# A change to a kernel

A Trainium2 kernel in raw Bass for eight cores. Each change is traced through the code before it is run; then its result is given, and at the end why.

## The inputs

From the reference program:

~~~python
kernel_name = 'mk_seq_preln_d1_jaxref_1024_8058e7'
def setup_inputs(seed: int = 0):
    np.random.seed(seed)
    _w = jnp.asarray
    def _L0_attn_setup():
        import jax, jax.numpy as jnp
        import numpy as np
        import math
        HIDDEN = 1024
        HEADS = 16
        HEAD_DIM = HIDDEN // HEADS
        NUM_FEATURES = 64
        B, N = (4, 4096)
        def _feature_map(x, rf):
            proj = jnp.einsum('bhnd,fd->bhnf', x, rf) / jnp.sqrt(jnp.float32(NUM_FEATURES))
            norm = jnp.linalg.norm(x, axis=-1, keepdims=True)
            return jnp.exp(proj - norm)
        key = jax.random.key(seed)
        ks = jax.random.split(key, 5)
        x = jax.random.normal(ks[0], (B, N, HIDDEN), dtype=jnp.float32)
        w_qkv = jax.random.normal(ks[1], (3 * HIDDEN, HIDDEN), dtype=jnp.float32) / math.sqrt(HIDDEN)
        w_out = jax.random.normal(ks[2], (HIDDEN, HIDDEN), dtype=jnp.float32) / math.sqrt(HIDDEN)
        b_out = jnp.zeros((HIDDEN,), dtype=jnp.float32)
        random_features = jax.random.normal(ks[3], (NUM_FEATURES, HEAD_DIM), dtype=jnp.float32)
        return {'x': x, 'w_qkv': w_qkv, 'w_out': w_out, 'b_out': b_out, 'random_features': random_features}
    _L0_attn_in = _L0_attn_setup()
    def _L0_ffn_setup():
        import jax, jax.numpy as jnp
        import numpy as np
        HIDDEN = 1024
        INTER = 4096
        key = jax.random.key(seed)
        k1, k2, k3, k4, k5 = jax.random.split(key, 5)
        hidden_states = jax.random.normal(k1, (4, 2048, HIDDEN), dtype=jnp.float32)
        W1 = jax.random.normal(k2, (HIDDEN, INTER), dtype=jnp.float32) * (1.0 / np.sqrt(HIDDEN))
        b1 = jax.random.normal(k3, (INTER,), dtype=jnp.float32) * 0.02
        W2 = jax.random.normal(k4, (INTER, HIDDEN), dtype=jnp.float32) * (1.0 / np.sqrt(INTER))
        b2 = jax.random.normal(k5, (HIDDEN,), dtype=jnp.float32) * 0.02
        return {'hidden_states': hidden_states, 'W1': W1, 'b1': b1, 'W2': W2, 'b2': b2}
    _L0_ffn_in = _L0_ffn_setup()
    _d = {
        "L0_attn_x": _L0_attn_in["x"],
        "L0_attn_w_qkv": _L0_attn_in["w_qkv"],
        "L0_attn_w_out": _L0_attn_in["w_out"],
        "L0_attn_b_out": _L0_attn_in["b_out"],
        "L0_attn_random_features": _L0_attn_in["random_features"],
        "L0_ffn_W1": _L0_ffn_in["W1"],
        "L0_ffn_b1": _L0_ffn_in["b1"],
        "L0_ffn_W2": _L0_ffn_in["W2"],
        "L0_ffn_b2": _L0_ffn_in["b2"],
    }
    _x0 = _d["L0_attn_x"]
    _d["L0_attn_x"] = jax.random.normal(jax.random.fold_in(jax.random.key(seed), 1), (8, 2048, 1024), dtype=_x0.dtype)
    del _x0
    return _d
~~~

## The kernel

This version passes the check below. Parts that the changes do not touch are left out, as marked.

~~~python
import math
import numpy as np
from contextlib import ExitStack
import concourse.bass as bass
import concourse.mybir as mybir
from concourse.bass_utils import run_bass_kernel_spmd
F32 = mybir.dt.float32
BF16 = mybir.dt.bfloat16
AF = mybir.ActivationFunctionType
OP = mybir.AluOpType
NCORES = 8
D = 1024
T = 2048
INTER = 4096
C1 = 512
NC1 = T // C1
TH = 1024
NTH = T // TH
NG = 8
GI = INTER // NG
PE_SEMS = ("pe_sum", "pe_ssq", "pe_k", "pe_v", "pe_nk", "pe_kp", "pe_kv", "pe_ks", "pe_q", "pe_nq",
           "pe_qp", "pe_den", "pe_ex", "pe_m", "pe_out", "pe_f1", "pe_f2", "pe_st",
           "pe_avg", "pe_avq")
ACT_SEMS = ("act_mean", "act_lnv", "act_rstd", "act_k", "act_v", "act_nk", "act_nk2", "act_kp",
            "act_q", "act_qt", "act_e1", "act_e2", "act_e3", "act_sc", "act_kvb", "act_rr",
            "act_xb", "act_l2m", "act_l2v", "act_l2r", "act_h", "act_hi",
            "act_msq", "act_l2s", "act_l2q", "act_rl")
DVE_SEMS = ("dve_init", "dve_zero", "dve_xsq", "dve_msq", "dve_var", "dve_sub", "dve_u", "dve_ksq",
            "dve_kpre", "dve_kvs", "dve_ssb", "dve_qsq", "dve_den", "dve_qn", "dve_m",
            "dve_x2", "dve_l2q", "dve_l2v", "dve_l2s", "dve_u2", "dve_acc", "dve_o", "dve_lo")
DMA_SEMS = ("d_bias", "d_x0a", "d_x0b", "d_wka", "d_wkb", "d_obk", "d_obq", "d_rf", "d_wva", "d_wvb", "d_x1", "d_x2",
            "d_x3", "d_expf", "d_wq", "d_wo", "d_xr0", "d_xr1", "d_xr2", "d_xr3", "d_w1a", "d_w1b",
            "d_w2a", "d_w2b", "d_o0", "d_o1", "d_o2")
def build_nc():
    nc = bass.Bass("TRN2", target_bir_lowering=False)
    xT = nc.dram_tensor("xT", [D, T], F32, kind="ExternalInput").ap()
    wqkvT = nc.dram_tensor("wqkvT", [D, 3 * D], F32, kind="ExternalInput").ap()
    woutT = nc.dram_tensor("woutT", [D, D], F32, kind="ExternalInput").ap()
    w1 = nc.dram_tensor("w1", [D, INTER], F32, kind="ExternalInput").ap()
    w2 = nc.dram_tensor("w2", [INTER, D], F32, kind="ExternalInput").ap()
    rf2 = nc.dram_tensor("rf2", [128, 128], F32, kind="ExternalInput").ap()
    obk = nc.dram_tensor("obk", [128, 128], F32, kind="ExternalInput").ap()
    expf_h = nc.dram_tensor("expf", [128, 1024], F32, kind="ExternalInput").ap()
    obq_h = nc.dram_tensor("obq", [128, 64], F32, kind="ExternalInput").ap()
    bout_h = nc.dram_tensor("bout", [128, 8], F32, kind="ExternalInput").ap()
    b1_h = nc.dram_tensor("b1", [128, 32], F32, kind="ExternalInput").ap()
    b2_h = nc.dram_tensor("b2", [128, 8], F32, kind="ExternalInput").ap()
    outT = nc.dram_tensor("outT", [D, T], F32, kind="ExternalOutput").ap()
    xT_r = xT.rearrange("(dc p) t -> p dc t", p=128)
    wqkvT_r = wqkvT.rearrange("(dc p) o -> p dc o", p=128)
    woutT_r = woutT.rearrange("(dc p) o -> p dc o", p=128)
    w1_r = w1.rearrange("(dc p) i -> p dc i", p=128)
    w2_r = w2.rearrange("(ic p) o -> p ic o", p=128)
    outT_r = outT.rearrange("(j p) t -> p j t", p=128)
    with ExitStack() as es:
        S = {n: es.enter_context(nc.semaphore(n))
             for n in PE_SEMS + ACT_SEMS + DVE_SEMS + DMA_SEMS}
        def sbuf(n, sh, dt, stack=es):
            return stack.enter_context(nc.sbuf_tensor(n, sh, dt))
        cst = sbuf("cst", [128, 8], F32)
        bout = sbuf("bout_sb", [128, 8], F32)
        b1s = sbuf("b1_sb", [128, 32], F32)
        b2s = sbuf("b2_sb", [128, 8], F32)
        rf2b = sbuf("rf2_bf", [128, 128], BF16)
        obkb = sbuf("obk_bf", [128, 128], BF16)
        ones = sbuf("ones_bf", [128, 128], BF16)
# ... lines 67 to 73 left out
        kvb = sbuf("KV_bf", [128, 1024], BF16)
        ssb = sbuf("s_sb", [128, 8], F32)
        scols = sbuf("s_cols", [128, 256], BF16)
        nrmk = sbuf("nrmk", [128, 64], F32)
        nrmk2 = sbuf("nrmk2", [128, 64], F32)
        Mt = [sbuf(f"Mt{i}", [128, C1], BF16) for i in range(2)]
        Rt = [sbuf(f"Rt{i}", [128, C1], BF16) for i in range(2)]
        Vt = sbuf("Vt", [128, C1], F32)
        msq = sbuf("msq", [128, C1], F32)
# ... lines 83 to 86 left out
        U = sbuf("u", [128, 8 * T], BF16)
        qt = sbuf("qt_sb", [128, 8 * T], BF16)
        wqb = sbuf("wq_bf", [128, 8 * D], BF16)
        h_sb = wqb
# ... lines 91 to 102 left out
        x2 = sbuf("x2_sb", [128, 8 * T], F32)
# ... lines 104 to 108 left out
        ostg = [sbuf(f"ostg{i}", [128, TH], F32) for i in range(3)]
        PA = es.enter_context(nc.psum_tensor("PA", [128, 1024], F32))
        PB = es.enter_context(nc.psum_tensor("PB", [128, 1024], F32))
        PC = es.enter_context(nc.psum_tensor("PC", [128, 1024], F32))
        PD = es.enter_context(nc.psum_tensor("PD", [128, 1024], F32))
        def half(ps, k):
            return ps[:, 512 * k:512 * k + 512]
        A0, A1 = half(PA, 0), half(PA, 1)
        B0, B1 = half(PB, 0), half(PB, 1)
        K0, K1 = half(PC, 0), half(PC, 1)
        D0, D1 = half(PD, 0), half(PD, 1)
        BIG = [A0, A1]
        PROJ = [K0, K1]
        EXP = [B0, B1]
        def out_bank(c, j):
            return [A0, A1][j % 2] if c == 0 else [A0, A1, K0, K1][j % 4]
        W1g = [qt[:, 0:4096], qt[:, 4096:8192]]
        W2g = [qt[:, 8192:12288], qt[:, 12288:16384]]
        def cols8(ap):
            return ap.rearrange("p (j t) -> p j t", j=8)
        def piece(buf, c, k, n=1):
            return buf[:, c * 4096 + k * C1:c * 4096 + (k + n) * C1]
        def blk(buf, k, n=1):
            return buf[:, k * C1:(k + n) * C1]
        def u_done(c):
            return 8 + 2 * c
        def value_part(c, k):
            return (k % 4, k // 4) if c == 0 else (k // 2, k % 2)
        N_TABLE = 15
        N_INIT = 23
        def pe_prog(t):
            def mm(out, lhsT, rhs, k, n):
                return t.matmul(out, lhsT, rhs, start=k == 0, stop=k == n - 1)
            def ln1_first():
                t.wait_ge(S["dve_init"], N_INIT)
                for dc in range(8):
                    if dc % 4 == 0:
                        t.wait_ge(S["d_x0a" if dc == 0 else "d_x0b"], 16)
                    i = mm(D0, ones[:], blk(xst[0], dc), dc, 8)
                i.then_inc(S["pe_sum"], 1)
                for dc in range(8):
                    if dc % 4 == 0:
                        t.wait_ge(S["dve_xsq"], 1 + dc // 4)
                    i = mm(D1, ones[:], piece(U, 0, dc), dc, 8)
                i.then_inc(S["pe_ssq"], 1)
            def sums(x, x2):
                for i, src in enumerate((x, x2)):
                    for k in range(8):
                        a, g = divmod(k, 4)
                        m = t.matmul(D0[32 * g:32 * g + 32, :], sel[i][:], src(k),
                                     start=i == 0 and a == 0, stop=i == 1 and a == 1)
                return m
            def averages(n):
                t.wait_ge(S["act_hi"], n)
                t.wait_ge(S["dve_lo"], n)
                for i, bank in enumerate((D0, D1)):
                    t.matmul(bank, avg[i][:], part[0][:], start=True, stop=False)
                    m = t.matmul(bank, avg[i][:], part[1][:], start=False, stop=True)
                    m.then_inc(S["pe_avg" if i == 0 else "pe_avq"], 1)
            def ln1_sums(c):
                t.wait_ge(S[f"d_x{c}"], 16)
                t.wait_ge(S["act_mean"], c)
                t.wait_ge(S["act_nk"], 1 if c < 3 else 2)
                t.wait_ge(S["dve_xsq"], 2 * c + 2)
                sums(lambda k: blk(xst[c % 2], k), lambda k: piece(U, c, k)).then_inc(S["pe_st"], 1)
            def ln1_averages(c):
                t.wait_ge(S["dve_var"], c)
                if c > 1:
                    t.wait_ge(S["dve_ssb"], c - 1)
                averages(c)
            def key_group(c, j):
                n = 8 * c + j
                if n == 0:
                    t.wait_ge(S["d_wka"], 16)
                elif n == 4:
                    t.wait_ge(S["d_wkb"], 16)
                if n >= 2:
                    t.wait_ge(S["act_k"], n - 1)
                for dc in range(8):
                    if j == 0:
                        if c == 0:
                            t.wait_ge(S["dve_u"], dc + 1)
                        elif dc % 4 == 0:
                            t.wait_ge(S["dve_u"], u_done(c) - 1 + dc // 4)
                    i = mm(BIG[j % 2], wkb[:, dc * D + j * 128:dc * D + (j + 1) * 128],
                           piece(U, c, dc), dc, 8)
                i.then_inc(S["pe_k"], 1)
            def value_group(c, k):
                n = 8 * c + k
                s4, r = value_part(c, k)
                if n == 0:
                    t.wait_ge(S["d_wva"], 16)
                elif n == 4:
                    t.wait_ge(S["d_wvb"], 16)
                if k >= 2:
                    t.wait_ge(S["act_v"], n - 1)
                elif c > 0:
                    t.wait_ge(S["dve_kvs"], c)
                for dc in range(8):
                    i = mm(EXP[k % 2],
                           U[:, c * 4096 + dc * C1 + s4 * 128:c * 4096 + dc * C1 + (s4 + 1) * 128],
                           wvb[:, dc * D + r * 512:dc * D + (r + 1) * 512], dc, 8)
                i.then_inc(S["pe_v"], 1)
            def key_norms(c):
                if c == 0:
                    t.wait_ge(S["d_obk"], 16)
                t.wait_ge(S["dve_ksq"], 8 * c + 8)
                t.wait_ge(S["act_mean"], min(c + 2, NC1) if c > 0 else 1)
                if c > 0:
                    t.wait_ge(S["act_nk"], c)
                for s4 in range(4):
                    for j in range(8):
                        i = mm(D0[:, s4 * 16:(s4 + 1) * 16],
                               sqb[:, j * C1 + s4 * 128:j * C1 + (s4 + 1) * 128],
                               obkb[:, 16 * j:16 * (j + 1)], j, 8)
                i.then_inc(S["pe_nk"], 1)
            def key_features(c, s4):
                n = 4 * c + s4
                if n == 0:
                    t.wait_ge(S["d_rf"], 16)
                else:
                    t.wait_ge(S["dve_kpre"], n)
                for p in range(8):
                    i = t.matmul(PC[:, p * 128:(p + 1) * 128],
                                 k_c[:, p * C1 + s4 * 128:p * C1 + (s4 + 1) * 128],
                                 rf2b[:], start=True, stop=True)
                i.then_inc(S["pe_kp"], 1)
# ... lines 236 to 346 left out
            def ln2_averages(i):
                if i == 0:
                    t.wait_ge(S["dve_den"], NC1)
                else:
                    t.wait_ge(S["dve_l2v"], i)
                averages(NC1 + i)
# ... lines 353 to 373 left out
            def ffn_down(gp, th):
# ... lines 375 to 378 left out
                for j in range(8):
# ... lines 380 to 383 left out
                    elif n == 1:
                        t.wait_ge(S["act_l2s"], NC1)
                        t.wait_ge(S["dve_l2v"], NC1)
                    elif n - 1 <= 48:
                        t.wait_ge(S["dve_acc"], n - 1)
                    else:
                        t.wait_ge(S["dve_o"], n - 1 - 48)
                    for icg in range(8):
                        if j == 0 and icg in (0, 7):
                            t.wait_ge(S["act_h"], b0 + (7 if icg == 0 else 8))
                        for r in range(2):
                            m = mm(half(ps, r),
# ... lines 396 to 400 left out
            for c in range(NC1):
# ... lines 402 to 410 left out
                for k in range(8):
                    value_group(c, k)
                    if k == 1:
                        key_norms(c)
                    if k % 2 == 1:
                        key_features(c, k // 2)
                    if c == 0 and k == 3:
                        ln1_sums(1)
                    if c == 0 and k == 5:
                        ln1_averages(1)
            for s in range(8):
                for j in range(8):
# ... lines 423 to 462 left out
        def act_prog(s):
            def sums_copy(n):
                s.wait_ge(S["pe_st"], n)
                s.copy(out=part[0][:], in_=D0).then_inc(S["act_hi"], 1)
            def mean(c):
                if c == 0:
                    s.wait_ge(S["pe_sum"], 1)
                    s.mul(Mt[0][:], D0, cst[:, 0:1]).then_inc(S["act_mean"], 1)
                else:
                    s.wait_ge(S["pe_avg"], c)
                    s.copy(out=Mt[c % 2][:], in_=D0).then_inc(S["act_mean"], 1)
            def rstd(c):
                s.wait_ge(S["dve_var"], c + 1)
                s.activation(out=msq[:], in_=Vt[:], func=AF.Ln,
                             bias=cst[:, 1:2]).then_inc(S["act_lnv"], 1)
                s.wait_ge(S["act_lnv"], c + 1)
                if c >= 2:
                    s.wait_ge(S["dve_u"], u_done(c - 2))
                s.activation(out=Rt[c % 2][:], in_=msq[:], func=AF.Exp,
                             scale=cst[:, 5:6]).then_inc(S["act_rstd"], 1)
            def key_copy(c, j):
                s.wait_ge(S["pe_k"], 8 * c + j + 1)
                if c > 0 and j == 0:
                    s.wait_ge(S["pe_kp"], 4 * c)
                    s.wait_ge(S["dve_ksq"], 8 * c)
                s.copy(out=blk(k_c, j), in_=BIG[j % 2]).then_inc(S["act_k"], 1)
            def value_copy(c, k):
                s4, r = value_part(c, k)
                s.wait_ge(S["pe_v"], 8 * c + k + 1)
                if c > 0 and k == 0:
                    s.wait_ge(S["pe_kv"], c)
                s.copy(out=v_c[:, s4 * D + r * 512:s4 * D + (r + 1) * 512],
                       in_=EXP[k % 2]).then_inc(S["act_v"], 1)
            def key_norms(c):
                s.wait_ge(S["pe_nk"], c + 1)
                s.activation(out=nrmk[:], in_=D0[:, 0:64], func=AF.Ln).then_inc(S["act_nk"], 1)
                s.wait_ge(S["act_nk"], c + 1)
                if c > 0:
                    s.wait_ge(S["dve_kpre"], 4 * c)
                s.activation(out=nrmk2[:], in_=nrmk[:], func=AF.Exp,
                             scale=cst[:, 4:5]).then_inc(S["act_nk2"], 1)
            def key_exp(c, s4):
                s.wait_ge(S["dve_kpre"], 4 * c + s4 + 1)
                if c > 0 and s4 == 0:
                    s.wait_ge(S["pe_ks"], c)
                s.activation(out=kp_c[:, s4 * D:(s4 + 1) * D], in_=kpre[s4 % 2][:],
                             func=AF.Exp).then_inc(S["act_kp"], 1)
            def query_copy(c, j):
                s.wait_ge(S["pe_q"], 8 * c + j + 1)
                if c > 0:
                    s.wait_ge(S["pe_qp"], 8 * (c - 1) + j + 1)
                    if j == 0:
                        s.wait_ge(S["dve_qsq"], 8 * c)
                s.copy(out=blk(q_c, j), in_=BIG[j % 2]).then_inc(S["act_q"], 1)
            def query_exp(c, p):
                s.wait_ge(S["pe_qp"], 8 * c + p + 1)
                s.activation(out=piece(qt, c, p), in_=PROJ[p % 2], func=AF.Exp,
                             scale=cst[:, 2:3]).then_inc(S["act_qt"], 1)
# ... lines 521 to 556 left out
            def ln2_square(i, j):
                s.wait_ge(S["dve_x2"], 8 * i + j + 1)
                s.activation(out=piece(U, i, j), in_=piece(x2, i, j),
                             func=AF.Square).then_inc(S["act_l2q"], 1)
            def ln2_mean(i):
                s.wait_ge(S["pe_avg"], NC1 + i)
                if i >= 2:
                    s.wait_ge(S["dve_l2s"], 2 * (i - 2) + 2)
                s.copy(out=Mt[i % 2][:], in_=D0).then_inc(S["act_l2m"], 1)
                s.activation(out=msq[:], in_=D0, func=AF.Square).then_inc(S["act_l2s"], 1)
            def ln2_rstd(i):
# ... lines 568 to 573 left out
                s.activation(out=Rt[i % 2][:], in_=msq[:], func=AF.Exp,
                             scale=cst[:, 5:6]).then_inc(S["act_l2r"], 1)
            s.wait_ge(S["dve_init"], N_INIT)
            mean(0)
            rstd(0)
            for c in range(NC1):
                for j in range(8):
                    key_copy(c, j)
# ... lines 582 to 589 left out
                key_norms(c)
                value_copy(c, 2)
                key_exp(c, 0)
                value_copy(c, 3)
                if c == 0:
                    sums_copy(1)
                value_copy(c, 4)
                key_exp(c, 1)
                value_copy(c, 5)
                if c == 0:
                    mean(1)
                    rstd(1)
                value_copy(c, 6)
                key_exp(c, 2)
                value_copy(c, 7)
                key_exp(c, 3)
# ... lines 606 to 661 left out
        def dve_prog(v):
            def init(ap, val):
                v.memset(ap, val).then_inc(S["dve_init"], 1)
            def x_square(c):
                v.wait_ge(S[f"d_x{c}"], 16)
                for h in range(2):
                    a = blk(xst[c % 2], 4 * h, 4)
                    v.tensor_mul(piece(U, c, 4 * h, 4), a, a).then_inc(S["dve_xsq"], 1)
            def sums_rest(n):
                v.wait_ge(S["pe_st"], n)
                v.wait_ge(S["act_hi"], n)
                v.tensor_sub(part[1][:], D0, part[0][:]).then_inc(S["dve_lo"], 1)
            def mean_square(c):
                v.wait_ge(S["act_mean"], c + 1)
                if c > 0:
                    v.wait_ge(S["act_rstd"], c)
                v.tensor_mul(msq[:], Mt[c % 2][:], Mt[c % 2][:]).then_inc(S["dve_msq"], 1)
            def variance(c):
                v.wait_ge(S["dve_msq"], c + 1)
                if c == 0:
                    v.wait_ge(S["pe_ssq"], 1)
                    v.scalar_tensor_tensor(out=Vt[:], in0=D1, scalar=cst[:, 0:1], in1=msq[:],
                                           op0=OP.mult, op1=OP.subtract).then_inc(S["dve_var"], 1)
                else:
                    v.wait_ge(S["pe_avq"], c)
                    v.tensor_sub(Vt[:], D1, msq[:]).then_inc(S["dve_var"], 1)
            def center(c):
                for h in range(2):
                    a = cols8(blk(xst[c % 2], 0, 8))[:, 4 * h:4 * h + 4]
                    v.tensor_sub(a, a, Mt[c % 2][:, None, :].broadcast_to(
                        [128, 4, C1])).then_inc(S["dve_sub"], 1)
# ... lines 693 to 700 left out
            def key_square(c, j):
                v.wait_ge(S["act_k"], 8 * c + j + 1)
                if c > 0 and j == 0:
                    v.wait_ge(S["pe_nk"], c)
                v.tensor_mul(blk(sqb, j), blk(k_c, j), blk(k_c, j)).then_inc(S["dve_ksq"], 1)
            def key_exponent(c, s4):
                v.wait_ge(S["pe_kp"], 4 * c + s4 + 1)
                v.wait_ge(S["act_nk2"], c + 1)
                if 4 * c + s4 >= 2:
                    v.wait_ge(S["act_kp"], 4 * c + s4 - 1)
                v.scalar_tensor_tensor(
                    out=kpre[s4 % 2].ap().rearrange("p (a b f) -> p a b f", a=8, b=2),
                    in0=PC.ap().rearrange("p (a b f) -> p a b f", a=8, b=2),
                    scalar=cst[:, 2:3],
                    in1=nrmk2[:, s4 * 16:(s4 + 1) * 16].rearrange(
                        "p (a b) -> p a b", a=8)[:, :, :, None].broadcast_to([128, 8, 2, 64]),
                    op0=OP.mult, op1=OP.subtract).then_inc(S["dve_kpre"], 1)
# ... lines 718 to 738 left out
            def fold_copy(p):
                v.wait_ge(S["pe_m"], p + 1)
                v.tensor_copy(out=Mb[:, p * D:(p + 1) * D], in_=PB[:]).then_inc(S["dve_m"], 1)
            def denom(c):
                v.wait_ge(S["pe_den"], c + 1)
                v.wait_ge(S["act_e3"], c + 1)
                if c > 0:
                    v.wait_ge(S["act_rr"], c)
                v.tensor_add(rD[:], D1, rE[c % 2][:]).then_inc(S["dve_den"], 1)
            def normalise(c, p):
                v.wait_ge(S["pe_ex"], 8 * c + p + 1)
                v.tensor_mul(piece(qt, c, p), EXP[p % 2], piece(qt, c, p)).then_inc(S["dve_qn"], 1)
            def residual(c, j):
                v.wait_ge(S["pe_out"], 8 * c + j + 1)
                if j == 0:
                    v.wait_ge(S[f"d_xr{c}"], 16)
                v.scalar_tensor_tensor(out=piece(x2, c, j), in0=out_bank(c, j),
                                       scalar=bout[:, j:j + 1], in1=piece(x2, c, j),
                                       op0=OP.add, op1=OP.add).then_inc(S["dve_x2"], 1)
            def ln2_square(h):
                v.wait_ge(S["act_xb"], 4 * h + 4)
                a = blk(xb2[0], 4 * h, 4)
                v.tensor_mul(piece(U, 0, 4 * h, 4), a, a).then_inc(S["dve_l2q"], 1)
            def ln2_variance(i):
                v.wait_ge(S["pe_avq"], NC1 + i)
                v.wait_ge(S["act_l2s"], i + 1)
                if i > 0:
                    v.wait_ge(S["act_l2r"], i)
                v.tensor_sub(Vt[:], D1, msq[:]).then_inc(S["dve_l2v"], 1)
            def ln2_center(i, h):
                a = cols8(blk(xb2[i % 2], 0, 8))[:, 4 * h:4 * h + 4]
                v.wait_ge(S["act_l2m"], i + 1)
                v.tensor_sub(a, a, Mt[i % 2][:, None, :].broadcast_to(
                    [128, 4, C1])).then_inc(S["dve_l2s"], 1)
# ... lines 773 to 788 left out
            init(avg[1][:], 1.0 / 16384.0)
            v.wait_ge(S["dve_init"], N_TABLE)
            for g in range(4):
                init(avg[0][32 * g:32 * g + 16, :], 1.0 / 16384.0)
                init(avg[1][32 * g:32 * g + 16, :], 0.0)
            for h in range(2):
                v.wait_ge(S["d_x0a" if h == 0 else "d_x0b"], 16)
                a = blk(xst[0], 4 * h, 4)
                v.tensor_mul(piece(U, 0, 4 * h, 4), a, a).then_inc(S["dve_xsq"], 1)
            v.wait_ge(S["dve_init"], N_INIT)
            mean_square(0)
            variance(0)
            v.wait_ge(S["dve_xsq"], 2)
            for dc in range(8):
                v.tensor_sub(blk(xst[0], dc), blk(xst[0], dc), Mt[0][:]).then_inc(S["dve_sub"], 1)
            v.wait_ge(S["act_rstd"], 1)
            for dc in range(8):
                v.wait_ge(S["dve_sub"], dc + 1)
                v.tensor_mul(piece(U, 0, dc), blk(xst[0], dc), Rt[0][:]).then_inc(S["dve_u"], 1)
            v.memset(kvb[:], 0.0).then_inc(S["dve_zero"], 1)
            v.memset(scols[:], 0.0).then_inc(S["dve_zero"], 1)
            for j in range(8):
                key_square(0, j)
            key_exponent(0, 0)
            x_square(1)
            key_exponent(0, 1)
            sums_rest(1)
            mean_square(1)
# ... lines 817 to 889 left out
            for gp in range(NG // 2):
                for th in range(NTH):
                    for j in range(8):
                        n = 16 * gp + 8 * th + j
                        ps = (PC if j % 2 == 0 else PD).ap().rearrange("p (c t) -> p c t", c=2)
                        xs = x2v[:, 2 * th:2 * th + 2, j, :]
                        v.wait_ge(S["pe_f2"], n + 1)
                        if gp == 0 and j == 0:
                            v.wait_ge(S["dve_x2"], 16 * th + 16)
                            v.wait_ge(S["act_xb"], 16 * th + 16)
                        elif gp > 0:
                            v.wait_ge(S["dve_acc"], n - 15)
                        if gp < NG // 2 - 1:
                            v.tensor_add(xs, xs, ps).then_inc(S["dve_acc"], 1)
                        else:
# ... lines 905 to 907 left out
                            v.scalar_tensor_tensor(
                                out=ostg[k % 3].ap().rearrange("p (c t) -> p c t", c=2), in0=ps,
                                scalar=b2s[:, j:j + 1], in1=xs,
                                op0=OP.add, op1=OP.add).then_inc(S["dve_o"], 1)
        def pool_prog(g):
            def load(out, in_, sem):
                g.dma_start(out=out, in_=in_).then_inc(S[sem], 16)
            x0v = cols8(xst[0].ap())
            load(x0v[:, 0:4], xT_r[:, 0:4, 0:C1], "d_x0a")
            load(x0v[:, 4:8], xT_r[:, 4:8, 0:C1], "d_x0b")
            load(cols8(wkb.ap())[:, :, 0:512], wqkvT_r[:, :, 1024:1536], "d_wka")
            load(cols8(wkb.ap())[:, :, 512:1024], wqkvT_r[:, :, 1536:2048], "d_wkb")
            load(obkb[:], obk, "d_obk")
            load(obqb[:], obq_h, "d_obq")
            load(rf2b[:], rf2, "d_rf")
            load(cols8(wvb.ap())[:, :, 0:512], wqkvT_r[:, :, 2048:2560], "d_wva")
            load(cols8(wvb.ap())[:, :, 512:1024], wqkvT_r[:, :, 2560:3072], "d_wvb")
            load(cols8(xst[1].ap()), xT_r[:, :, C1:2 * C1], "d_x1")
            load(expfb[:], expf_h, "d_expf")
            g.wait_ge(S["dve_u"], u_done(0))
            g.wait_ge(S["pe_sum"], 1)
            load(cols8(xst[0].ap()), xT_r[:, :, 2 * C1:3 * C1], "d_x2")
            load(cols8(wqb.ap()), wqkvT_r[:, :, 0:1024], "d_wq")
            g.wait_ge(S["dve_u"], u_done(1))
            g.wait_ge(S["pe_st"], 1)
            load(cols8(xst[1].ap()), xT_r[:, :, 3 * C1:4 * C1], "d_x3")
            g.wait_ge(S["pe_k"], 32)
            load(cols8(wob.ap()), woutT_r[:, :, :], "d_wo")
            def load_w1(k):
                load(W1g[k % 2].rearrange("p (dc i) -> p dc i", dc=8),
                     w1_r[:, :, k * GI:(k + 1) * GI], "d_w1a" if k % 2 == 0 else "d_w1b")
            def load_w2(k):
                load(W2g[k % 2].rearrange("p (ic o) -> p ic o", ic=4),
                     w2_r[:, 4 * k:4 * k + 4, :], "d_w2a" if k % 2 == 0 else "d_w2b")
            for c in range(4):
                g.wait_ge(S["pe_out"], 8 * c + 8)
                if c < 2:
                    load_w1(c)
                else:
                    load_w2(c - 2)
            for gp in range(NG // 2 - 1):
                for gg in range(2):
                    g.wait_ge(S["pe_f1"], 16 * gp + 12 + 4 * gg)
                    load_w1(2 * gp + 2 + gg)
                g.wait_ge(S["pe_f2"], 16 * gp + 16)
                load_w2(2 * gp + 2)
                load_w2(2 * gp + 3)
        def sp_prog(q):
            q.dma_start(out=bout[:], in_=bout_h).then_inc(S["d_bias"], 16)
            q.dma_start(out=b1s[:], in_=b1_h).then_inc(S["d_bias"], 16)
            q.dma_start(out=b2s[:], in_=b2_h).then_inc(S["d_bias"], 16)
            def load_residual(c):
                q.dma_start(out=cols8(piece(x2, c, 0, 8)),
                            in_=xT_r[:, :, c * C1:(c + 1) * C1]).then_inc(S[f"d_xr{c}"], 16)
            q.wait_ge(S["dve_u"], u_done(3))
            q.wait_ge(S["pe_st"], NC1 - 1)
            load_residual(0)
            q.wait_ge(S["pe_v"], 32)
            load_residual(2)
            q.wait_ge(S["pe_kp"], 16)
            q.wait_ge(S["act_kp"], 16)
            q.wait_ge(S["dve_ksq"], 32)
            load_residual(3)
            q.wait_ge(S["pe_m"], 8)
            load_residual(1)
            for th in range(NTH):
                for j in range(8):
                    k = 8 * th + j
                    q.wait_ge(S["dve_o"], k + 1)
                    if k >= 3:
                        q.wait_ge(S[f"d_o{k % 3}"], 16 * (k // 3))
                    q.dma_start(out=outT_r[:, j, th * TH:(th + 1) * TH],
                                in_=ostg[k % 3][:]).then_inc(S[f"d_o{k % 3}"], 16)
            for b, n in ((0, 6), (1, 5), (2, 5)):
                q.wait_ge(S[f"d_o{b}"], 16 * n)
        with nc.Block() as block:
            block.tensor(pe_prog)
# ... lines 985 to 989 left out
def kernel(L0_attn_x, L0_attn_w_qkv, L0_attn_w_out, L0_attn_b_out,
           L0_attn_random_features, L0_ffn_W1, L0_ffn_b1, L0_ffn_W2, L0_ffn_b2):
    x = np.asarray(L0_attn_x, dtype=np.float32)
    wqkvT = np.ascontiguousarray(np.asarray(L0_attn_w_qkv, np.float32).T)
    woutT = np.ascontiguousarray(np.asarray(L0_attn_w_out, np.float32).T)
    w1 = np.ascontiguousarray(np.asarray(L0_ffn_W1, np.float32))
    w2 = np.ascontiguousarray(np.asarray(L0_ffn_W2, np.float32))
    rf = np.asarray(L0_attn_random_features, np.float32)
    b_out = np.asarray(L0_attn_b_out, np.float32)
    b1 = np.asarray(L0_ffn_b1, np.float32)
    b2 = np.asarray(L0_ffn_b2, np.float32)
    rf2 = np.zeros((128, 128), np.float32)
    rf2[0:64, 0:64] = rf.T
    rf2[64:128, 64:128] = rf.T
    obk = np.zeros((128, 128), np.float32)
# ... lines 1005 to 1007 left out
    expf = np.zeros((128, 1024), np.float32)
# ... lines 1009 to 1012 left out
    obq = np.zeros((2, 64, 2, 8, 2, 2), np.float32)
# ... lines 1014 to 1016 left out
    obq = np.ascontiguousarray(obq.reshape(128, 64))
    bout_h = np.ascontiguousarray(b_out.reshape(8, 128).T)
    b1_h = np.ascontiguousarray(b1.reshape(32, 128).T)
    b2_h = np.ascontiguousarray(b2.reshape(8, 128).T)
    nc = build_nc()
    in_maps = []
    for c in range(NCORES):
        in_maps.append({
            "xT": np.ascontiguousarray(x[c].T),
            "wqkvT": wqkvT, "woutT": woutT, "w1": w1, "w2": w2,
            "rf2": rf2, "obk": obk, "obq": obq, "expf": expf,
            "bout": bout_h, "b1": b1_h, "b2": b2_h,
        })
    res = run_bass_kernel_spmd(nc, in_maps, core_ids=list(range(NCORES)))
    out = np.stack([np.ascontiguousarray(r["outT"].T) for r in res.results], axis=0)
    return out
~~~

## The check

Each version is built for the chip and then run in the instruction-level simulator with its race detector on. The run must end, and the outputs must be finite and agree with the reference within bounds. A version can fail by a data race, a semaphore race, a deadlock, NaN or inf, wrong values, a read of memory that it has not written, or a refusal by the build. The simulator fills memory that was never written with NaN and refuses most reads of bytes that still belong to an earlier tile.

## Change 1, to the kernel above

~~~diff
--- before.py
+++ after.py
@@ -19,25 +19,27 @@
 NG = 8
 GI = INTER // NG
 PE_SEMS = ("pe_sum", "pe_ssq", "pe_k", "pe_v", "pe_nk", "pe_kp", "pe_kv", "pe_ks", "pe_q", "pe_nq",
-           "pe_qp", "pe_den", "pe_ex", "pe_m", "pe_out", "pe_f1", "pe_f2", "pe_st",
+           "pe_qp", "pe_den", "pe_ex", "pe_m", "pe_out", "pe_f1", "pe_f2", "pe_last", "pe_st",
            "pe_avg", "pe_avq")
-ACT_SEMS = ("act_mean", "act_lnv", "act_rstd", "act_k", "act_v", "act_nk", "act_nk2", "act_kp",
+ACT_SEMS = ("act_mean", "act_m0", "act_lnv", "act_rstd", "act_k", "act_v", "act_nk", "act_nk2", "act_kp",
             "act_q", "act_qt", "act_e1", "act_e2", "act_e3", "act_sc", "act_kvb", "act_rr",
             "act_xb", "act_l2m", "act_l2v", "act_l2r", "act_h", "act_hi",
             "act_msq", "act_l2s", "act_l2q", "act_rl")
 DVE_SEMS = ("dve_init", "dve_zero", "dve_xsq", "dve_msq", "dve_var", "dve_sub", "dve_u", "dve_ksq",
             "dve_kpre", "dve_kvs", "dve_ssb", "dve_qsq", "dve_den", "dve_qn", "dve_m",
             "dve_x2", "dve_l2q", "dve_l2v", "dve_l2s", "dve_u2", "dve_acc", "dve_o", "dve_lo")
-DMA_SEMS = ("d_bias", "d_x0a", "d_x0b", "d_wka", "d_wkb", "d_obk", "d_obq", "d_rf", "d_wva", "d_wvb", "d_x1", "d_x2",
+DMA_SEMS = ("d_bias", "d_x0a", "d_x0b", "d_x0c", "d_x0d", "d_wka", "d_wkb", "d_wkc", "d_wkd", "d_obk", "d_obq", "d_rf", "d_wva", "d_wvb", "d_x1", "d_x2",
             "d_x3", "d_expf", "d_wq", "d_wo", "d_xr0", "d_xr1", "d_xr2", "d_xr3", "d_w1a", "d_w1b",
             "d_w2a", "d_w2b", "d_o0", "d_o1", "d_o2")
 def build_nc():
     nc = bass.Bass("TRN2", target_bir_lowering=False)
-    xT = nc.dram_tensor("xT", [D, T], F32, kind="ExternalInput").ap()
-    wqkvT = nc.dram_tensor("wqkvT", [D, 3 * D], F32, kind="ExternalInput").ap()
-    woutT = nc.dram_tensor("woutT", [D, D], F32, kind="ExternalInput").ap()
-    w1 = nc.dram_tensor("w1", [D, INTER], F32, kind="ExternalInput").ap()
-    w2 = nc.dram_tensor("w2", [INTER, D], F32, kind="ExternalInput").ap()
+    xs = nc.dram_tensor("xs", [NC1 * 128, 8 * C1], F32, kind="ExternalInput").ap()
+    wk = nc.dram_tensor("wk", [4 * 128, 2048], F32, kind="ExternalInput").ap()
+    wv = nc.dram_tensor("wv", [2 * 128, 4096], F32, kind="ExternalInput").ap()
+    wq = nc.dram_tensor("wq", [128, 8192], F32, kind="ExternalInput").ap()
+    wout = nc.dram_tensor("wout", [128, 8192], F32, kind="ExternalInput").ap()
+    w1 = nc.dram_tensor("w1", [NG * 128, 4096], F32, kind="ExternalInput").ap()
+    w2 = nc.dram_tensor("w2", [NG * 128, 4096], F32, kind="ExternalInput").ap()
     rf2 = nc.dram_tensor("rf2", [128, 128], F32, kind="ExternalInput").ap()
     obk = nc.dram_tensor("obk", [128, 128], F32, kind="ExternalInput").ap()
     expf_h = nc.dram_tensor("expf", [128, 1024], F32, kind="ExternalInput").ap()
@@ -46,11 +48,8 @@
     b1_h = nc.dram_tensor("b1", [128, 32], F32, kind="ExternalInput").ap()
     b2_h = nc.dram_tensor("b2", [128, 8], F32, kind="ExternalInput").ap()
     outT = nc.dram_tensor("outT", [D, T], F32, kind="ExternalOutput").ap()
-    xT_r = xT.rearrange("(dc p) t -> p dc t", p=128)
-    wqkvT_r = wqkvT.rearrange("(dc p) o -> p dc o", p=128)
-    woutT_r = woutT.rearrange("(dc p) o -> p dc o", p=128)
-    w1_r = w1.rearrange("(dc p) i -> p dc i", p=128)
-    w2_r = w2.rearrange("(ic p) o -> p ic o", p=128)
+    def rows(ap, k):
+        return ap[128 * k:128 * k + 128, :]
     outT_r = outT.rearrange("(j p) t -> p j t", p=128)
     with ExitStack() as es:
         S = {n: es.enter_context(nc.semaphore(n))
@@ -74,6 +73,7 @@
         kvb = sbuf("KV_bf", [128, 1024], BF16)
         ssb = sbuf("s_sb", [128, 8], F32)
         scols = sbuf("s_cols", [128, 256], BF16)
+        first = sbuf("first", [128, 1], F32)
         nrmk = sbuf("nrmk", [128, 64], F32)
         nrmk2 = sbuf("nrmk2", [128, 64], F32)
         Mt = [sbuf(f"Mt{i}", [128, C1], BF16) for i in range(2)]
@@ -132,25 +132,34 @@
             return buf[:, k * C1:(k + n) * C1]
         def u_done(c):
             return 8 + 2 * c
+        LAST = ((0, 512), (512, 768), (768, 1024))
+        LAST_BANKS = [D0, D1, A0]
         def value_part(c, k):
             return (k % 4, k // 4) if c == 0 else (k // 2, k % 2)
         N_TABLE = 15
-        N_INIT = 23
+        N_INIT = 24
         def pe_prog(t):
             def mm(out, lhsT, rhs, k, n):
                 return t.matmul(out, lhsT, rhs, start=k == 0, stop=k == n - 1)
+            def warm(n):
+                for _ in range(n):
+                    t.matmul(B0, ones[:], piece(U, 3, 0), start=True, stop=True)
             def ln1_first():
                 t.wait_ge(S["dve_init"], N_INIT)
-                for dc in range(8):
-                    if dc % 4 == 0:
-                        t.wait_ge(S["d_x0a" if dc == 0 else "d_x0b"], 16)
-                    i = mm(D0, ones[:], blk(xst[0], dc), dc, 8)
-                i.then_inc(S["pe_sum"], 1)
-                for dc in range(8):
-                    if dc % 4 == 0:
-                        t.wait_ge(S["dve_xsq"], 1 + dc // 4)
-                    i = mm(D1, ones[:], piece(U, 0, dc), dc, 8)
+                warm(14)
+                for q in range(5):
+                    if q < 4:
+                        t.wait_ge(S["d_x0" + "abcd"[q]], 16)
+                        for dc in (2 * q, 2 * q + 1):
+                            i = mm(D0, ones[:], blk(xst[0], dc), dc, 8)
+                        if q == 3:
+                            i.then_inc(S["pe_sum"], 1)
+                    if q > 0:
+                        t.wait_ge(S["dve_xsq"], q)
+                        for dc in (2 * q - 2, 2 * q - 1):
+                            i = mm(D1, ones[:], piece(U, 0, dc), dc, 8)
                 i.then_inc(S["pe_ssq"], 1)
+                warm(14)
             def sums(x, x2):
                 for i, src in enumerate((x, x2)):
                     for k in range(8):
@@ -169,7 +178,7 @@
                 t.wait_ge(S[f"d_x{c}"], 16)
                 t.wait_ge(S["act_mean"], c)
                 t.wait_ge(S["act_nk"], 1 if c < 3 else 2)
-                t.wait_ge(S["dve_xsq"], 2 * c + 2)
+                t.wait_ge(S["dve_xsq"], 2 * c + 4)
                 sums(lambda k: blk(xst[c % 2], k), lambda k: piece(U, c, k)).then_inc(S["pe_st"], 1)
             def ln1_averages(c):
                 t.wait_ge(S["dve_var"], c)
@@ -178,10 +187,8 @@
                 averages(c)
             def key_group(c, j):
                 n = 8 * c + j
-                if n == 0:
-                    t.wait_ge(S["d_wka"], 16)
-                elif n == 4:
-                    t.wait_ge(S["d_wkb"], 16)
+                if c == 0 and j % 2 == 0:
+                    t.wait_ge(S["d_wk" + "abcd"[j // 2]], 16)
                 if n >= 2:
                     t.wait_ge(S["act_k"], n - 1)
                 for dc in range(8):
@@ -190,7 +197,8 @@
                             t.wait_ge(S["dve_u"], dc + 1)
                         elif dc % 4 == 0:
                             t.wait_ge(S["dve_u"], u_done(c) - 1 + dc // 4)
-                    i = mm(BIG[j % 2], wkb[:, dc * D + j * 128:dc * D + (j + 1) * 128],
+                    i = mm(BIG[j % 2], wkb[:, j // 2 * 2048 + dc * 256 + j % 2 * 128:
+                                               j // 2 * 2048 + dc * 256 + j % 2 * 128 + 128],
                            piece(U, c, dc), dc, 8)
                 i.then_inc(S["pe_k"], 1)
             def value_group(c, k):
@@ -207,7 +215,7 @@
                 for dc in range(8):
                     i = mm(EXP[k % 2],
                            U[:, c * 4096 + dc * C1 + s4 * 128:c * 4096 + dc * C1 + (s4 + 1) * 128],
-                           wvb[:, dc * D + r * 512:dc * D + (r + 1) * 512], dc, 8)
+                           wvb[:, r * 4096 + dc * 512:r * 4096 + (dc + 1) * 512], dc, 8)
                 i.then_inc(S["pe_v"], 1)
             def key_norms(c):
                 if c == 0:
@@ -388,6 +396,14 @@
                         t.wait_ge(S["dve_acc"], n - 1)
                     else:
                         t.wait_ge(S["dve_o"], n - 1 - 48)
+                    if n == 63:
+                        for k, (c0, c1) in enumerate(LAST):
+                            for icg in range(8):
+                                m = mm(LAST_BANKS[k][:, 0:c1 - c0], W2g[icg // 4][:, (icg % 4) * 1024 + j * 128:
+                                                                   (icg % 4) * 1024 + (j + 1) * 128],
+                                       h_sb[:, icg * 1024 + c0:icg * 1024 + c1], icg, 8)
+                            m.then_inc(S["pe_last"], 1)
+                        continue
                     for icg in range(8):
                         if j == 0 and icg in (0, 7):
                             t.wait_ge(S["act_h"], b0 + (7 if icg == 0 else 8))
@@ -414,9 +430,9 @@
                         key_norms(c)
                     if k % 2 == 1:
                         key_features(c, k // 2)
-                    if c == 0 and k == 3:
+                    if c == 0 and k == 2:
                         ln1_sums(1)
-                    if c == 0 and k == 5:
+                    if c == 0 and k == 4:
                         ln1_averages(1)
             for s in range(8):
                 for j in range(8):
@@ -574,7 +590,10 @@
                 s.activation(out=Rt[i % 2][:], in_=msq[:], func=AF.Exp,
                              scale=cst[:, 5:6]).then_inc(S["act_l2r"], 1)
             s.wait_ge(S["dve_init"], N_INIT)
+            s.activation(out=first[:], in_=cst[:, 0:1], func=AF.Ln)
             mean(0)
+            s.activation(out=msq[:], in_=D0, func=AF.Square,
+                         scale=cst[:, 0:1]).then_inc(S["act_m0"], 1)
             rstd(0)
             for c in range(NC1):
                 for j in range(8):
@@ -590,15 +609,16 @@
                 key_norms(c)
                 value_copy(c, 2)
                 key_exp(c, 0)
-                value_copy(c, 3)
                 if c == 0:
                     sums_copy(1)
+                value_copy(c, 3)
                 value_copy(c, 4)
-                key_exp(c, 1)
-                value_copy(c, 5)
                 if c == 0:
                     mean(1)
+                key_exp(c, 1)
+                if c == 0:
                     rstd(1)
+                value_copy(c, 5)
                 value_copy(c, 6)
                 key_exp(c, 2)
                 value_copy(c, 7)
@@ -673,12 +693,13 @@
                 v.tensor_sub(part[1][:], D0, part[0][:]).then_inc(S["dve_lo"], 1)
             def mean_square(c):
                 v.wait_ge(S["act_mean"], c + 1)
-                if c > 0:
-                    v.wait_ge(S["act_rstd"], c)
+                v.wait_ge(S["act_rstd"], c)
                 v.tensor_mul(msq[:], Mt[c % 2][:], Mt[c % 2][:]).then_inc(S["dve_msq"], 1)
             def variance(c):
-                v.wait_ge(S["dve_msq"], c + 1)
+                if c > 0:
+                    v.wait_ge(S["dve_msq"], c)
                 if c == 0:
+                    v.wait_ge(S["act_m0"], 1)
                     v.wait_ge(S["pe_ssq"], 1)
                     v.scalar_tensor_tensor(out=Vt[:], in0=D1, scalar=cst[:, 0:1], in1=msq[:],
                                            op0=OP.mult, op1=OP.subtract).then_inc(S["dve_var"], 1)
@@ -791,26 +812,31 @@
             for g in range(4):
                 init(avg[0][32 * g:32 * g + 16, :], 1.0 / 16384.0)
                 init(avg[1][32 * g:32 * g + 16, :], 0.0)
-            for h in range(2):
-                v.wait_ge(S["d_x0a" if h == 0 else "d_x0b"], 16)
-                a = blk(xst[0], 4 * h, 4)
-                v.tensor_mul(piece(U, 0, 4 * h, 4), a, a).then_inc(S["dve_xsq"], 1)
-            v.wait_ge(S["dve_init"], N_INIT)
-            mean_square(0)
+            init(piece(U, 3, 0), 0.0)
+            for q in range(4):
+                v.wait_ge(S["d_x0" + "abcd"[q]], 16)
+                a = blk(xst[0], 2 * q, 2)
+                v.tensor_mul(piece(U, 0, 2 * q, 2), a, a).then_inc(S["dve_xsq"], 1)
+            def first_center(dc):
+                v.tensor_sub(blk(xst[0], dc), blk(xst[0], dc), Mt[0][:]).then_inc(S["dve_sub"], 1)
+            v.wait_ge(S["act_mean"], 1)
+            first_center(0)
+            first_center(1)
             variance(0)
-            v.wait_ge(S["dve_xsq"], 2)
-            for dc in range(8):
-                v.tensor_sub(blk(xst[0], dc), blk(xst[0], dc), Mt[0][:]).then_inc(S["dve_sub"], 1)
+            for dc in range(2, 6):
+                first_center(dc)
             v.wait_ge(S["act_rstd"], 1)
             for dc in range(8):
                 v.wait_ge(S["dve_sub"], dc + 1)
                 v.tensor_mul(piece(U, 0, dc), blk(xst[0], dc), Rt[0][:]).then_inc(S["dve_u"], 1)
+                if dc < 2:
+                    first_center(6 + dc)
             v.memset(kvb[:], 0.0).then_inc(S["dve_zero"], 1)
             v.memset(scols[:], 0.0).then_inc(S["dve_zero"], 1)
             for j in range(8):
                 key_square(0, j)
+            x_square(1)
             key_exponent(0, 0)
-            x_square(1)
             key_exponent(0, 1)
             sums_rest(1)
             mean_square(1)
@@ -893,6 +919,17 @@
                         n = 16 * gp + 8 * th + j
                         ps = (PC if j % 2 == 0 else PD).ap().rearrange("p (c t) -> p c t", c=2)
                         xs = x2v[:, 2 * th:2 * th + 2, j, :]
+                        if n == 63:
+                            for k, (c0, c1) in enumerate(LAST):
+                                v.wait_ge(S["pe_last"], k + 1)
+                                if k == 0:
+                                    v.wait_ge(S["dve_acc"], n - 15)
+                                    v.wait_ge(S["d_o0"], 80)
+                                v.scalar_tensor_tensor(
+                                    out=ostg[0][:, c0:c1], in0=LAST_BANKS[k][:, 0:c1 - c0], scalar=b2s[:, j:j + 1],
+                                    in1=x2v[:, 2 + c0 // 512, j, c0 % 512:c0 % 512 + c1 - c0],
+                                    op0=OP.add, op1=OP.add).then_inc(S["dve_o"], 1)
+                            continue
                         v.wait_ge(S["pe_f2"], n + 1)
                         if gp == 0 and j == 0:
                             v.wait_ge(S["dve_x2"], 16 * th + 16)
@@ -912,33 +949,31 @@
         def pool_prog(g):
             def load(out, in_, sem):
                 g.dma_start(out=out, in_=in_).then_inc(S[sem], 16)
-            x0v = cols8(xst[0].ap())
-            load(x0v[:, 0:4], xT_r[:, 0:4, 0:C1], "d_x0a")
-            load(x0v[:, 4:8], xT_r[:, 4:8, 0:C1], "d_x0b")
-            load(cols8(wkb.ap())[:, :, 0:512], wqkvT_r[:, :, 1024:1536], "d_wka")
-            load(cols8(wkb.ap())[:, :, 512:1024], wqkvT_r[:, :, 1536:2048], "d_wkb")
+            for q in range(4):
+                load(blk(xst[0], 2 * q, 2), rows(xs, 0)[:, 1024 * q:1024 * q + 1024],
+                     "d_x0" + "abcd"[q])
+            for q in range(4):
+                load(wkb[:, 2048 * q:2048 * q + 2048], rows(wk, q), "d_wk" + "abcd"[q])
             load(obkb[:], obk, "d_obk")
+            load(rf2b[:], rf2, "d_rf")
+            load(wvb[:, 0:4096], rows(wv, 0), "d_wva")
+            load(xst[1][:], rows(xs, 1), "d_x1")
+            load(wvb[:, 4096:8192], rows(wv, 1), "d_wvb")
             load(obqb[:], obq_h, "d_obq")
-            load(rf2b[:], rf2, "d_rf")
-            load(cols8(wvb.ap())[:, :, 0:512], wqkvT_r[:, :, 2048:2560], "d_wva")
-            load(cols8(wvb.ap())[:, :, 512:1024], wqkvT_r[:, :, 2560:3072], "d_wvb")
-            load(cols8(xst[1].ap()), xT_r[:, :, C1:2 * C1], "d_x1")
             load(expfb[:], expf_h, "d_expf")
             g.wait_ge(S["dve_u"], u_done(0))
             g.wait_ge(S["pe_sum"], 1)
-            load(cols8(xst[0].ap()), xT_r[:, :, 2 * C1:3 * C1], "d_x2")
-            load(cols8(wqb.ap()), wqkvT_r[:, :, 0:1024], "d_wq")
+            load(xst[0][:], rows(xs, 2), "d_x2")
+            load(wqb[:], wq, "d_wq")
             g.wait_ge(S["dve_u"], u_done(1))
             g.wait_ge(S["pe_st"], 1)
-            load(cols8(xst[1].ap()), xT_r[:, :, 3 * C1:4 * C1], "d_x3")
+            load(xst[1][:], rows(xs, 3), "d_x3")
             g.wait_ge(S["pe_k"], 32)
-            load(cols8(wob.ap()), woutT_r[:, :, :], "d_wo")
+            load(wob[:], wout, "d_wo")
             def load_w1(k):
-                load(W1g[k % 2].rearrange("p (dc i) -> p dc i", dc=8),
-                     w1_r[:, :, k * GI:(k + 1) * GI], "d_w1a" if k % 2 == 0 else "d_w1b")
+                load(W1g[k % 2], rows(w1, k), "d_w1a" if k % 2 == 0 else "d_w1b")
             def load_w2(k):
-                load(W2g[k % 2].rearrange("p (ic o) -> p ic o", ic=4),
-                     w2_r[:, 4 * k:4 * k + 4, :], "d_w2a" if k % 2 == 0 else "d_w2b")
+                load(W2g[k % 2], rows(w2, k), "d_w2a" if k % 2 == 0 else "d_w2b")
             for c in range(4):
                 g.wait_ge(S["pe_out"], 8 * c + 8)
                 if c < 2:
@@ -953,12 +988,12 @@
                 load_w2(2 * gp + 2)
                 load_w2(2 * gp + 3)
         def sp_prog(q):
+            q.wait_ge(S["d_x0d"], 16)
             q.dma_start(out=bout[:], in_=bout_h).then_inc(S["d_bias"], 16)
             q.dma_start(out=b1s[:], in_=b1_h).then_inc(S["d_bias"], 16)
             q.dma_start(out=b2s[:], in_=b2_h).then_inc(S["d_bias"], 16)
             def load_residual(c):
-                q.dma_start(out=cols8(piece(x2, c, 0, 8)),
-                            in_=xT_r[:, :, c * C1:(c + 1) * C1]).then_inc(S[f"d_xr{c}"], 16)
+                q.dma_start(out=piece(x2, c, 0, 8), in_=rows(xs, c)).then_inc(S[f"d_xr{c}"], 16)
             q.wait_ge(S["dve_u"], u_done(3))
             q.wait_ge(S["pe_st"], NC1 - 1)
             load_residual(0)
@@ -970,15 +1005,18 @@
             load_residual(3)
             q.wait_ge(S["pe_m"], 8)
             load_residual(1)
-            for th in range(NTH):
-                for j in range(8):
-                    k = 8 * th + j
-                    q.wait_ge(S["dve_o"], k + 1)
-                    if k >= 3:
-                        q.wait_ge(S[f"d_o{k % 3}"], 16 * (k // 3))
-                    q.dma_start(out=outT_r[:, j, th * TH:(th + 1) * TH],
-                                in_=ostg[k % 3][:]).then_inc(S[f"d_o{k % 3}"], 16)
-            for b, n in ((0, 6), (1, 5), (2, 5)):
+            for k in range(15):
+                th, j = divmod(k, 8)
+                q.wait_ge(S["dve_o"], k + 1)
+                if k >= 3:
+                    q.wait_ge(S[f"d_o{k % 3}"], 16 * (k // 3))
+                q.dma_start(out=outT_r[:, j, th * TH:(th + 1) * TH],
+                            in_=ostg[k % 3][:]).then_inc(S[f"d_o{k % 3}"], 16)
+            for k, (c0, c1) in enumerate(LAST):
+                q.wait_ge(S["dve_o"], 16 + k)
+                q.dma_start(out=outT_r[:, 7, TH + c0:TH + c1],
+                            in_=ostg[0][:, c0:c1]).then_inc(S["d_o0"], 16)
+            for b, n in ((0, 8), (1, 5), (2, 5)):
                 q.wait_ge(S[f"d_o{b}"], 16 * n)
         with nc.Block() as block:
             block.tensor(pe_prog)
@@ -1019,14 +1057,19 @@
     b1_h = np.ascontiguousarray(b1.reshape(32, 128).T)
     b2_h = np.ascontiguousarray(b2.reshape(8, 128).T)
     nc = build_nc()
+    wq, wk, wv = (wqkvT[:, i * D:(i + 1) * D] for i in range(3))
+    def tiled(w, cols):
+        return np.ascontiguousarray(w.reshape(w.shape[0] // 128, 128, -1, cols).transpose(
+            2, 1, 0, 3)).reshape(-1, w.shape[0] // 128 * cols)
+    shared = {
+        "wk": tiled(wk, 256), "wv": tiled(wv, 512), "wq": tiled(wq, D), "wout": tiled(woutT, D),
+        "w1": tiled(w1, GI),
+        "w2": np.ascontiguousarray(w2.reshape(NG, 4, 128, D).transpose(0, 2, 1, 3)).reshape(-1, 4 * D),
+        "rf2": rf2, "obk": obk, "obq": obq, "expf": expf, "bout": bout_h, "b1": b1_h, "b2": b2_h,
+    }
     in_maps = []
     for c in range(NCORES):
-        in_maps.append({
-            "xT": np.ascontiguousarray(x[c].T),
-            "wqkvT": wqkvT, "woutT": woutT, "w1": w1, "w2": w2,
-            "rf2": rf2, "obk": obk, "obq": obq, "expf": expf,
-            "bout": bout_h, "b1": b1_h, "b2": b2_h,
-        })
+        in_maps.append({"xs": tiled(np.ascontiguousarray(x[c].T), C1), **shared})
     res = run_bass_kernel_spmd(nc, in_maps, core_ids=list(range(NCORES)))
     out = np.stack([np.ascontiguousarray(r["outT"].T) for r in res.results], axis=0)
     return out
~~~

### Trace

1. Hunks in order.
- Semaphores: `pe_last`, `act_m0`, `d_x0c/d`, `d_wkc/d` are added. DRAM inputs are renamed and pre-tiled (`xs`, `wk`, `wv`, `wq`, `wout`, `w1`, `w2`), with `rows`.
- `first` [128,1] F32 is added; `LAST`, `LAST_BANKS` (D0, D1, A0); `N_INIT` 24.
- PE: `warm` (writes B0, reads U piece 3,0); `ln1_first` interleaves D0 and D1; the `dve_xsq` count, the `wkb`/`wvb` indices and the n == 63 split change; `ln1_sums(1)` and `ln1_averages(1)` run earlier.
- ACT: an early Ln into `first`, a Square of D0 into `msq`; copies reordered for c = 0.
- DVE: `mean_square`/`variance` counts, four square steps, `first_center`, `x_square(1)` earlier, n == 63 split.
- Pool and SP: contiguous loads, new order, three last stores. Host: `tiled`.

2. Semaphore total: 20 + 26 + 23 + 27 = 96 before, 102 after; the Trainium skill gives 256 per core. `first` adds 4 bytes per partition before padding.

3. Host layouts. `tiled(wk, 256)` goes (8,128,4,256) to (4,128,8,256) to [512, 2048]; row block q, column dc*256 + c. PE reads `j // 2 * 2048 + dc * 256 + j % 2 * 128`. For j = 0, dc = 0 that is column 0; for j = 5, dc = 3, 4096 + 768 + 128, which is key columns 640..767; for j = 7, dc = 7, 6144 + 1792 + 128. These match. `wv` gives [256, 4096], read at r*4096 + dc*512. `wq` and `wout` give [128, 8192] in the old dc-major layout. `xs` gives [512, 4096], one block per chunk, dc*512 + t, matching `blk` and `piece`. `w1` gives [1024, 4096], and `w2` as (8,128,4,1024) gives the (ic o) order. All seven agree with their declared shapes.

4. Does the local `xs = x2v[...]` break the DRAM name? It is local to `dve_prog`; `pool_prog` and `sp_prog` close over the outer `xs`. The SP residual is F32 to F32, so nothing casts on that queue. The loads with bf16 targets stay on the gpsimd queue.

5. Init count. Fifteen table inits plus eight in the g loop give 23; `init(piece(U, 3, 0), 0.0)` gives 24. It comes before any DVE data wait, so PE and ACT pass. `warm` reads `ones` and U(3,0), both written by then.

6. Removed DVE wait on `N_INIT`: `variance(0)` reads `cst`. DVE first waits `act_mean` 1, ACT waits `dve_init` 24 before `mean(0)`, so the constants have landed.

7. Removed wait on `dve_xsq` 2 before the in-place subtraction. Can `first_center(0)` overwrite xst[0] before the square has read it? PE trips: q = 0 sums 0,1; q = 1 sums 2,3, then waits `dve_xsq` 1; q = 2 waits 2; q = 3 sums 6,7 and increments `pe_sum`. So `act_mean` 1 implies `dve_xsq` 2: squares of blocks 0..3 are complete, which covers blocks 0 and 1. `variance(0)` waits `pe_ssq`, reached after `dve_xsq` 4, so blocks 2..7 are covered. PE's own xst reads end before `pe_sum`.

8. `dve_sub`: 0,1, then 2..5, then 6 and 7 after `dve_u` steps 0 and 1. At dc = 6 the wait is 7, at dc = 7 it is 8, both issued earlier. No self-deadlock.

9. The Square reads D0 after `act_mean` has already fired. Could PE rewrite D0 meanwhile? The next writer, `key_norms(0)`, waits `dve_ksq` 8; DVE reaches that after `variance(0)`, which waits `act_m0`. PE's writes meanwhile go to D1 and B0, other banks. `msq` is then rewritten by `rstd(0)` only after `dve_var` 1. The value is (D0*cst)^2, with `cst` column 0 being the same mean factor as in `mean`.

10. `mean_square` now first runs for c = 1, so `dve_msq` reaches 1, and `variance(1)` waits `dve_msq` c = 1. `ln1_sums(1)` waits 2*1 + 4 = 6 = 4 + 2; c = 3 waits 10 = 4 + 6.

11. Warm bank and data. The second `warm(14)` writes B0 with no reader pending, and `value_group` later starts B0 on the same engine. U(3,0) is rewritten by DVE's chunk 3 square, long after DVE has waited on later PE counts such as `pe_kp` 1; the skill has matmuls complete in program order.

12. Deadlock for c = 0. PE: values 0,1, norms, features 0, value 2, `ln1_sums(1)`, value 3, features 1, value 4, `ln1_averages(1)`, value 5, features 2. `ln1_sums` needs `dve_xsq` 6, available because `x_square(1)` precedes `key_exponent(0,0)` and depends only on `d_x1`, and `act_nk` 1, before `value_copy(2)` on ACT. ACT `sums_copy(1)` needs `pe_st` 1, already issued. Value 4 needs `act_v` 3. Averages need `act_hi` 1 and `dve_lo` 1; DVE gets there after `pe_kp` 2, which is features 1, earlier on PE. ACT `mean(1)` follows `value_copy(4)`, whose group precedes the averages. `key_exp(0,1)` needs `dve_kpre` 2, earlier on DVE.

13. `rstd(1)` waits `dve_var` 2. The call of `variance(1)` is in a left-out part after `mean_square(1)`. Even a `key_exponent(0,2)` in between needs of PE only `pe_kp` 3: value 5 with `act_v` 4, supplied by copies 0..3. Nothing printed closes a cycle; the exact unseen position stays a small residue.

14. Key loads: j = 0, 2, 4, 6 wait `d_wka..d`. Value waits fall at n = 0 and n = 4, and `value_part(0,k)` uses r = 0 for k < 4. `d_x2` still waits `dve_u` 8 and `pe_sum`; moved `obqb` keeps its own semaphore. SP's new wait `d_x0d` 16 needs only the unconditional Pool load.

15. n = 63 on PE. The wait is `dve_o` 62 - 48 = 14, which is n = 61, the last reader of PD, so D0 and D1 are free. A0: its last use would be the up projection, read on ACT under `act_h`; PE waited `b0 + 8` at n = 56. `ffn_up` is left out, but that wait covers the whole final `h_sb`. Widths 512, 256, 256 each fit one bank, each group starts at icg = 0. `pe_f2` ends at 63; printed waiters need at most 63 (DVE, n = 62) and 48 (Pool).

16. n = 63 on DVE. `dve_acc` 48 is n = 47, the last update of the j = 7, th = 1 columns. `d_o0` 80 is five stores, k = 0, 3, 6, 9, 12, all issued before. The slices x2v [2, 0:512], [3, 0:256], [3, 256:512] match `LAST`. DVE reads D0 while PE writes D1: different banks.

17. SP: k = 0..14, then `dve_o` 16, 17, 18, each matching one increment. Three stores bring `d_o0` to 128 = 16*8, and the only wait after them asks for the full total, so no partial mix can meet it.

18. Weighing: no fault follows from the printed lines. The riskiest access is the in-place `first_center(0)` over xst[0]; it is closed by `t.wait_ge(S["dve_xsq"], q)` preceding the `pe_sum` increment. The forecast is a pass, with the residue of the unseen `variance(1)` position and `ffn_up` banks.

Verdict before the run: it passes the check (chance of passing: 87 in 100).

### Result

The version passed the check. It also gave the right result on a Trainium2 chip.

## Why change 1 passed

A near version failed with a data race:

~~~text
PsumBankConflict: PSUM bank conflict (core 0): DVE READ(PD) and the earlier PE WRITE(PD) both use PSUM bank 7, partitions 0-31, and nothing orders them: the earlier instruction is PE instruction #3920 and engine DVE is only synchronized with PE instructions through #3912.
Prior Instruction I-4508 :  PE Matmult out=[dt.float32@PD_set+768:[[1024, 128], [1, 256]]] in=[dt.bfloat16@wq_bf_set+7936:[[8192, 128], [1, 256]], dt.bfloat16@qt_sb_set+16256:[[16384, 128], [1, 128]]] start_tensor_calc=False stop_tensor_calc=True tile_size=(128, 128) tile_position=(0, 0)  update:S[pe_last]++1
[cut]
~~~

From that version to this one:

~~~diff
--- before.py
+++ after.py
@@ -134,4 +134,5 @@
             return 8 + 2 * c
         LAST = ((0, 512), (512, 768), (768, 1024))
+        LAST_BANKS = [D0, D1, A0]
         def value_part(c, k):
             return (k % 4, k // 4) if c == 0 else (k // 2, k % 2)
@@ -399,5 +400,5 @@
                         for k, (c0, c1) in enumerate(LAST):
                             for icg in range(8):
-                                m = mm(ps[:, c0:c1], W2g[icg // 4][:, (icg % 4) * 1024 + j * 128:
+                                m = mm(LAST_BANKS[k][:, 0:c1 - c0], W2g[icg // 4][:, (icg % 4) * 1024 + j * 128:
                                                                    (icg % 4) * 1024 + (j + 1) * 128],
                                        h_sb[:, icg * 1024 + c0:icg * 1024 + c1], icg, 8)
@@ -926,5 +927,5 @@
                                     v.wait_ge(S["d_o0"], 80)
                                 v.scalar_tensor_tensor(
-                                    out=ostg[0][:, c0:c1], in0=PD[:, c0:c1], scalar=b2s[:, j:j + 1],
+                                    out=ostg[0][:, c0:c1], in0=LAST_BANKS[k][:, 0:c1 - c0], scalar=b2s[:, j:j + 1],
                                     in1=x2v[:, 2 + c0 // 512, j, c0 % 512:c0 % 512 + c1 - c0],
                                     op0=OP.add, op1=OP.add).then_inc(S["dve_o"], 1)
~~~

The easiest place to break is the split of the last tile. After `m.then_inc(S["pe_last"], 1)`, PE starts the next group while DVE evacuates the previous one. The only order DVE has is `v.wait_ge(S["pe_last"], k + 1)`, which covers groups up to k and nothing later.

The near version wrote `ps[:, c0:c1]` and read `PD[:, c0:c1]`. Columns 512 to 767 and 768 to 1023 are both in the second half of PD. In the message, PE #3920 writes at `PD_set+768` with `stop_tensor_calc=True` and updates `pe_last`, so it ends the third group. DVE is ordered only through #3912, eight matmuls earlier, the end of the second group. The DVE read is therefore likely that of columns 512 to 767.

`LAST_BANKS = [D0, D1, A0]` gives each group its own bank, so every possible overlap (D0 read beside D1 or A0 write, D1 read beside A0 write) is clear. The rule, from the message and the Trainium skill's PSUM page, is that two engines collide on a bank and partition quadrant even at disjoint columns; the page measured that on trn2 as an error. The near version on a chip: not run.

The trace in hindsight. The forecast was right. Step 16 decided it: "DVE reads D0 while PE writes D1: different banks". The pairs with A0 (D0 or D1 read beside A0 write) were left unstated but hold by the same list. Step 18 ranked the in-place `first_center(0)` as riskiest; the near failure puts the final split beside it. Steps 13 and 15 rested partly on left-out lines: the place of `variance(1)`, and the earlier use of A0 ("would be the up projection"). The pass settles both for the simulator, and the correct chip result agrees with it.

To carry over. When a final PSUM tile is split so that one engine drains a part while TensorE fills the next, map each part to its 2 KiB bank. A wait per part orders only finished parts, so adjacent parts in one bank and quadrant still collide.
